# A change to a kernel

A Trainium2 kernel in raw Bass. Each change is traced through the code before it is run; then its result is given, and at the end why.

## The inputs

The reference program's inputs, by name, type and shape:

~~~text
x: float32 [128, 64, 128]
ctx_1024: float32 [128, 64, 128]
L0_xattn_Wk_w: float32 [128, 128]
L0_xattn_Wk_b: float32 [128]
L0_xattn_Wq_w: float32 [128, 128]
L0_xattn_Wq_b: float32 [128]
L0_xattn_Wv_w: float32 [128, 128]
L0_xattn_Wv_b: float32 [128]
L0_xattn_Wo_w: float32 [128, 128]
L0_xattn_Wo_b: float32 [128]
L0_ffn_qweights: int32 [6, 128, 128]
L0_ffn_scales: float32 [6, 128, 8]
L0_ffn_biases: float32 [6, 128]
L0_ffn_lora_a: float32 [6, 32, 128]
L0_ffn_lora_b: float32 [6, 128, 32]
L0_ffn_ln_gamma: float32 [3, 128]
L0_ffn_ln_beta: float32 [3, 128]
~~~

## The kernel

This version passes the check below. Parts that the changes do not touch are left out, as marked.

~~~python
from contextlib import ExitStack
import concourse.bass as bass
from concourse import mybir
F32 = mybir.dt.float32
F16 = mybir.dt.float16
BF16 = mybir.dt.bfloat16
I32 = mybir.dt.int32
ALU = mybir.AluOpType
ACT = mybir.ActivationFunctionType
AX_X = mybir.AxisListType.X
AX_XY = mybir.AxisListType.XY
BATCH, SEQ, D = 128, 64, 128
HEADS = 16
DH = D // HEADS
TOKENS = BATCH * SEQ
P = 128
TILE = P
CHUNK = 512
TPC = CHUNK // TILE
ADJ = 2
BANDS = HEADS // ADJ
NCHUNK = TOKENS // CHUNK
PPC = CHUNK // (2 * SEQ)
GROUPS = 4
# ... lines 25 to 29 left out
NLIN = 6
# ... lines 31 to 34 left out
ROW_BQ, ROW_BK, ROW_BV, ROW_BO = 0, 1, 2, 3
ROW_BL = 4
ROW_GAMMA = ROW_BL + NLIN
ROW_BETA = ROW_GAMMA + NBLK
NROWS = ROW_BETA + NBLK
BIAS_ROWS = [ROW_BV, ROW_BO, ROW_BL, ROW_BL + 2, ROW_BL + 4]
STAGES = 8
EARLY = {0: (12, 3), 1: (13, 3), 2: (15, 0), 3: (16, 0), 4: (16, 2)}
FIRST_STEP = 5
def build(nc, x, ctx_in, wk, bk, wq, bq, wv, bv, wo, bo, qw, qs, qb, la, lb, gamma, beta, out):
# ... lines 45 to 49 left out
    k_dram = nc.dram_tensor("k_parts", [NCHUNK, P, 2, CHUNK], F16, kind="Internal").ap()
    with ExitStack() as es:
        def sb(name, shape, dt=F32):
            return es.enter_context(nc.sbuf_tensor(name, shape, dt))
        def ps(name, shape, dt=F32):
            return es.enter_context(nc.psum_tensor(name, shape, dt))
        def sem(name):
            return es.enter_context(nc.semaphore(name))
        ident = sb("ident", [P, P])
# ... lines 59 to 71 left out
        cols = sb("cols", [P, NROWS])
# ... lines 73 to 76 left out
        bias3 = sb("bias3", [P, P], BF16)
        bias3_h = sb("bias3_h", [P, P], BF16)
        pick = sb("pick", [P, NROWS], BF16)
        pick_a = sb("pick_a", [P, NROWS])
        pick_row = sb("pick_row", [P, len(BIAS_ROWS), P], BF16)
        w_deq = sb("w_deq", [P, NLIN, P])
# ... lines 83 to 88 stand in the diff
        agg = sb("agg", [P, 4, TPC])
        neg2mean = sb("neg2mean", [P, TPC])
        veps4 = sb("veps4", [P, TPC])
        half_rstd = sb("half_rstd", [P, TPC])
        rstd = sb("rstd", [P, TPC])
        nmr = sb("nmr", [P, TPC])
        xln = sb("xln", [P, TPC, D])
        xln_t = sb("xln_t", [P, CHUNK])
        ctx_tr = [sb(f"ctx_tr{i}", [P, CHUNK]) for i in range(2)]
        parts = [sb(f"parts{i}", [P, 2, 2, CHUNK], F16) for i in range(2)]
        k_stack = [sb(f"k_stack{i}", [P, GROUPS, CHUNK], F16) for i in range(2)]
        q_stack = [sb(f"q_stack{i}", [P, GROUPS, SLOTS, CHUNK], F16) for i in range(2)]
        v_diag = [sb(f"v_diag{i}", [P, PPC * HEADS * 32]) for i in range(2)]
        negmax = [sb(f"negmax{i}", [P, SEQ], BF16) for i in range(2)]
        probs = [sb(f"probs{i}", [P, BANDS, SEQ, ADJ]) for i in range(4)]
        zsum = [sb(f"zsum{i}", [P, SEQ]) for i in range(2)]
        rz = [sb(f"rz{i}", [P, SEQ]) for i in range(4)]
        att_t = [sb(f"att_t{i}", [P, 2, CHUNK // 2]) for i in range(2)]
# ... lines 107 to 117 stand in the diff
        wo_ps = ps("wo_ps", [P, CHUNK])
        work0 = ps("work0", [P, CHUNK])
        work1 = ps("work1", [P, CHUNK])
        bank = [score_ps[0][:, 0:CHUNK], score_ps[0][:, CHUNK:], score_ps[1][:, 0:CHUNK], score_ps[1][:, CHUNK:],
                att_ps[:, :], wo_ps[:, :], work0[:, :], work1[:, :]]
# ... lines 123 to 126 left out
        s_const = sem("s_const")
# ... lines 128 to 131 left out
        s_wready = sem("s_wready")
        s_pick = sem("s_pick")
        s_deq = sem("s_deq")
        s_lbt_ps = sem("s_lbt_ps")
        s_lbt = sem("s_lbt")
        s_lora = sem("s_lora")
# ... lines 138 to 143 stand in the diff
        s_aggr = sem("s_aggr")
        s_bn = sem("s_bn")
        s_rstd = sem("s_rstd")
# ... lines 147 to 165 left out
        s_shifted = sem("s_shifted")
        s_exp = sem("s_exp")
        s_zsum = sem("s_zsum")
# ... lines 169 to 183 stand in the diff
            return not isinstance(c, int) or 0 <= c < NCHUNK
        def some(count):
            return not isinstance(count, int) or count > 0
        def query0(pair, b):
            return 256 * (pair // 2) + SEQ * (pair % 2) + TILE * b
        def early_steps(c, p, step):
            if isinstance(c, int):
# ... lines 191 to 201 left out
        def steps(eng, body):
# ... lines 203 to 207 left out
            for t in range(14, NCHUNK + STAGES - 1):
                body(t, t % 2)
        def product_bank(i):
            return bank[i % 4][:, P * (i // 4):P * (i // 4 + 1)]
        def layer_bank(i):
            return bank[(4, 5, 3)[i // 2]][:, P * (i % 2):P * (i % 2 + 1)]
        def first_layer_bank(v, t, par):
# ... lines 215 to 228 stand in the diff
            sp.dma_start(x_all[:, 0, :, :], x_t[0]).then_inc(s_xin[0], 16)
            for k, src in (("q", wq), ("k", wk)):
                sp.dma_start(w_in[k][:, :], src).then_inc(s_qk_load, 16)
            sp.dma_start(ctx_sb[0][:, :, :], ctx_t[0]).then_inc(s_ctxin[0], 16)
            for r, src in ((ROW_BQ, bq), (ROW_BK, bk), (ROW_BV, bv), (ROW_BO, bo)):
                sp.dma_start(rows[r:r + 1, :], src.rearrange("(a n) -> a n", a=1)).then_inc(s_row_load, 16)
            sp.dma_start(rows[ROW_BL:ROW_BL + NLIN, :], qb).then_inc(s_row_load, 16)
            sp.dma_start(rows[ROW_GAMMA:ROW_GAMMA + NBLK, :], gamma).then_inc(s_row_load, 16)
            sp.dma_start(rows[ROW_BETA:ROW_BETA + NBLK, :], beta).then_inc(s_row_load, 16)
            sp.dma_start(x_all[:, 1, :, :], x_t[1]).then_inc(s_xin[1], 16)
            for k, src in (("v", wv), ("o", wo)):
                sp.dma_start(w_in[k][:, :], src).then_inc(s_vo_load, 16)
            def chunk(c, par, half):
# ... lines 242 to 249 left out
                if live(c + 2):
                    sp.wait_ge(s_q_lo, c + 3)
                    sp.dma_start(q_dram[c + 2], parts[par][:, 0, :, :].rearrange("f l t -> f (l t)").unsqueeze(1)
                                 .broadcast_to([P, 2, 2 * CHUNK])).then_inc(s_q_out, 16)
                if live(c + 4):
                    if live(c + 2):
                        sp.wait_ge(s_ctx_ps, c + 3)
                    sp.dma_start(ctx_sb[par][:, :, :], ctx_t[c + 4]).then_inc(s_ctxin[par], 16)
                    if not isinstance(c, int) or c >= 0:
                        sp.dma_start(x_all[:, c + 4, :, :], x_t[c + 4]).then_inc(s_xnext[par], 16)
                if live(c + 2):
                    if live(c):
                        sp.wait_ge(s_scores, PPC * (c + 1))
# ... lines 263 to 269 stand in the diff
                        r = ROWS_PER_SLOT * s
                        sp.dma_start(q_stack[par][r:r + ROWS_PER_SLOT, :, s, :], src[s]).then_inc(s_stack[par], 16)
                    sp.wait_ge(s_k_out, 16 * (c + 3))
                    src = k_dram[c + 2].rearrange("(g r) l t -> (r l) g t", g=GROUPS)
                    for a in range(2):
                        sp.dma_start(k_stack[par][a:P:2, :, :], src).then_inc(s_stack[par], 16)
            def step(t, par):
                k = t - 7
                if live(k):
                    sp.wait_ge(p_out, k + 1)
                    sp.dma_start(out_t[k], x_all[:, k, :, :]).then_inc(s_store, 16)
            chunks(sp, chunk)
            steps(sp, step)
            sp.wait_ge(s_store, 16 * NCHUNK)
        @block.gpsimd
        def _(pool):
            nc.gpsimd.memset(ident[:, :], 0.0).then_inc(s_const, 1)
            pool.wait_ge(s_const, 1)
# ... lines 288 to 294 stand in the diff
                    nc.gpsimd.memset(wo_split[:, :, :, :], 0.0).then_inc(s_const, 1)
                    nc.gpsimd.memset(q_stack[0][:, :, :, :].bitcast(F32), 0.0).then_inc(s_const, 1)
                if isinstance(c, int) and c == -1:
                    nc.gpsimd.memset(q_stack[1][:, :, :, :].bitcast(F32), 0.0).then_inc(s_const, 1)
                for p in range(PPC):
                    n = PPC * c + p
# ... lines 301 to 309 left out
                    if p == 1 and live(c + 3):
# ... lines 311 to 323 left out
                        nc.gpsimd.tensor_tensor(veps4[:, :], agg[:, 1, :], agg[:, 3, :], ALU.add).then_inc(s_aggr, 1)
# ... lines 325 to 328 left out
                        nc.gpsimd.tensor_tensor(nmr[:, :], neg2mean[:, :], half_rstd[:, :], ALU.mult)
                        nc.gpsimd.tensor_scalar(rstd[:, :], half_rstd[:, :], 2.0, None, ALU.mult).then_inc(s_nmr, 1)
                    if isinstance(c, int) and c == -1 and p == 1:
                        for i in range(2):
                            nc.gpsimd.memset(v_diag[i][:, :], 0.0).then_inc(s_const, 1)
                    early_steps(c, p, step)
            def norm_scales(b, lo, hi, count):
# ... lines 336 to 344 stand in the diff
                        pool.wait_ge(p_z[3], t - 6)
                    norm_scales(0, 0 if live(t) else TPC, 2 * TPC if live(t - 6) else TPC, t + 1)
                if live(t - 4) or live(t - 2):
                    if live(t - 5):
                        pool.wait_ge(p_z[2], t - 4)
                    if live(t - 3):
                        pool.wait_ge(p_z[1], t - 2)
                    norm_scales(1, 0 if live(t - 4) else TPC, 2 * TPC if live(t - 2) else TPC, t - 1)
                if live(t):
                    if some(t - 1):
                        pool.wait_ge(p_zt[0], t - 1)
# ... lines 356 to 365 stand in the diff
        @block.vector
        def _(dve):
            dve.wait_ge(s_const, 2)
            nc.vector.tensor_copy(ident_bf[:, :], ident[:, :]).then_inc(s_cast, 1)
            nc.vector.tensor_scalar(neg_ident[:, :], ident[:, :], -1.0, None, ALU.mult).then_inc(s_cast, 1)
            def small_weights():
                nc.vector.tensor_tensor(pick_a[:, :], ident[:, 0:NROWS], ident[:, 32:32 + NROWS], ALU.add).then_inc(s_pick, 1)
                dve.wait_ge(s_pick, 1)
                nc.vector.tensor_tensor(pick[:, :], pick_a[:, :], ident[:, 64:64 + NROWS], ALU.add).then_inc(s_pick, 1)
                dve.wait_ge(s_pick, 2)
                for i, r in enumerate(BIAS_ROWS):
                    nc.vector.tensor_copy(pick_row[:, i, :], pick[:, r:r + 1].broadcast_to([P, P])).then_inc(s_pick, 1)
# ... lines 378 to 384 stand in the diff
                dve.wait_ge(s_split, 2)
                nc.vector.tensor_copy(bias3[32:32 + NROWS, :], row_r1[:, :]).then_inc(s_split, 1)
                nc.vector.tensor_copy(row_mid[:, :], row_r1[:, :]).then_inc(s_split, 1)
                dve.wait_ge(s_split, 4)
                nc.vector.tensor_tensor(row_r2[:, :], row_r1[:, :], row_mid[:, :],
                                        ALU.subtract).then_inc(s_split, 1)
                dve.wait_ge(s_split, 5)
                nc.vector.tensor_copy(bias3[64:64 + NROWS, :], row_r2[:, :]).then_inc(s_split, 1)
                dve.wait_ge(s_split, 6)
                nc.vector.tensor_copy(bias3_h[:, :].rearrange("p (h j) -> p h j", j=DH),
                                      bias3[:, :].rearrange("p (j h) -> p h j", j=DH)).then_inc(s_split, 1)
                dve.wait_ge(s_vo_load, 16 * 2)
                wo_cols = w_in["o"][:, :].rearrange("p (j o u) -> p o u j", o=2, u=8)
                for o in range(2):
                    for b in range(2):
                        dst = wo_split[:, o, b, :].rearrange("p (u b j) -> p b u j", u=8, b=2)
                        nc.vector.tensor_copy(dst[:, b], wo_cols[:, o]).then_inc(s_wperm, 1)
            def feed_forward_weights():
                dve.wait_ge(s_fload, 16 * 5)
                nc.vector.tensor_scalar(w_deq[:, :, :], qw_in[:, :, :], 1.0 / 7.5, -1.0, ALU.mult,
                                        ALU.add).then_inc(s_deq, 1)
                dve.wait_ge(s_deq, 1)
                nc.vector.tensor_tensor(
                    w_deq[:, :, :].rearrange("p l (s e) -> p (l s) e", e=GROUP),
                    w_deq[:, :, :].rearrange("p l (s e) -> p (l s) e", e=GROUP),
                    qs_in[:, :, :].rearrange("p l s -> p (l s)").unsqueeze(2).broadcast_to([P, NLIN * NSC, GROUP]),
                    ALU.mult).then_inc(s_deq, 1)
                dve.wait_ge(s_lbt_ps, 2)
                nc.vector.tensor_copy(lb_t[0][:, :], bank[0][:, 0:P]).then_inc(s_lbt, 1)
# ... lines 414 to 435 stand in the diff
                for p in range(PPC):
                    n = PPC * c + p
                    if live(c):
                        dve.wait_ge(s_scores, n + 1)
                        if some(n - 1):
                            dve.wait_ge(s_shifted, n - 1)
                        nc.vector.tensor_reduce(negmax[p % 2][:, :],
                                                score_ps[p % 2][:, :].rearrange("p (h k) -> p k h", k=SEQ),
                                                AX_X, ALU.max, negate=True).then_inc(s_negmax, 1)
# ... lines 445 to 457 left out
                    if live(mc):
                        m = n - 1
                        q = (p - 1) % 2
                        dve.wait_ge(s_exp, m + 1)
                        nc.vector.tensor_reduce(zsum[q][:, :], probs[(p - 1) % 4][:, :, :, :].rearrange("p u k s -> p k u s"),
                                                AX_XY, ALU.add).then_inc(s_zsum, 1)
                        dve.wait_ge(s_zsum, m + 1)
                        nc.vector.reciprocal(rz[(p - 1) % 4][:, :], zsum[q][:, :]).then_inc(s_rz, 1)
                    if p == 3 and live(c - 2):
                        dve.wait_ge(s_wo, c - 1)
# ... lines 468 to 477 stand in the diff
                if isinstance(k, int) and k <= FIRST_STEP:
                    ins.then_inc(p_bn[0], 1)
            def step(t, par):
                if isinstance(t, int) and t <= FIRST_STEP:
                    dve.wait_ge(s_x2, t + 1 if t < FIRST_STEP else NCHUNK)
                if live(t) and isinstance(t, int) and t <= FIRST_STEP:
                    input_stats(t)
                if live(t - 6):
                    dve.wait_ge(p_y[3], t - 5)
                    for i in range(TPC):
# ... lines 488 to 494 stand in the diff
                        ins = nc.vector.bn_stats(st2[1][:, i, :], bank[1][:, TILE * i:TILE * (i + 1)])
                if live(t - 2):
                    dve.wait_ge(p_y[1], t - 1)
                    for i in range(TPC):
# ... lines 499 to 524 stand in the diff
        def _(act):
            def transposed(i):
                act.wait_ge(s_tr, (1, 2, 4)[i])
                nc.scalar.activation(w_t["qkv"[i]][:, :].rearrange("p (h j) -> p h j", j=DH),
                                     bank[i][:, 0:P].rearrange("p (j h) -> p h j", j=DH), ACT.Copy).then_inc(s_wready, 1)
            transposed(0)
            transposed(1)
            def transposed_layers():
                for u in range(NLIN // 2):
                    act.wait_ge(s_lint_ps, u + 1)
# ... lines 535 to 537 left out
            def chunk(c, par, half):
# ... lines 539 to 555 left out
                def normalised_input(k):
                    if live(k):
# ... lines 558 to 560 left out
                        for t in range(TPC):
                            ins = nc.scalar.activation(xln[:, t, :], x_all[:, k, t, :], ACT.Identity,
                                                       bias=nmr[:, t:t + 1], scale=rstd[:, t:t + 1])
# ... lines 564 to 580 left out
                if live(c + 2):
# ... lines 582 to 586 left out
                    nc.scalar.activation(parts[par][:, 0, 0, :], work0[:, :], ACT.Identity,
                                         bias=cols_h[:, ROW_BQ:ROW_BQ + 1]).then_inc(s_q_hi, 1)
                    act.wait_ge(s_q_rest, c + 3)
                    nc.scalar.activation(parts[par][:, 0, 1, :], work0[:, :], ACT.Identity,
                                         bias=cols_h[:, ROW_BQ:ROW_BQ + 1]).then_inc(s_q_lo, 1)
                early_steps(c, 1, step)
                if live(c - 1):
# ... lines 594 to 596 left out
                    nc.scalar.activation(att_t[1 - par][:, :, :].rearrange("p o t -> p (o t)"), att_ps[:, :],
                                         ACT.Copy).then_inc(s_att_t, 1)
                if live(c):
                    exponentials(2)
                if live(c + 2):
                    act.wait_ge(s_k_ps, c + 3)
                    if some(c + 1):
                        act.wait_ge(s_k_out, 16 * (c + 1))
                    nc.scalar.activation(parts[par][:, 1, 0, :], work1[:, :], ACT.Identity,
                                         bias=cols_h[:, ROW_BK:ROW_BK + 1]).then_inc(s_k_hi, 1)
                    act.wait_ge(s_k_rest, c + 3)
# ... lines 608 to 613 stand in the diff
                    exponentials(3)
                if not isinstance(c, int) or c != -1:
                    normalised_input(c + 3)
                if live(c + 1):
                    act.wait_ge(s_v_ps, c + 2)
# ... lines 619 to 625 stand in the diff
                            dst[:, :, 0:4:3, DH * b:DH * (b + 1)],
                            work0[SEQ * b:SEQ * (b + 1), :].rearrange("p (u s j) -> p u s j", s=2, j=DH), ACT.Copy)
# ... lines 628 to 639 stand in the diff
                    if live(k):
                        act.wait_ge(p_zt[v], k + 1)
                        if some(k):
                            act.wait_ge(p_c[v], k)
                        nc.scalar.activation(g[v - 1][:, :], transpose_bank(v, t, par), ACT.Gelu,
                                             bias=cols[:, ROW_BETA + v - 1:ROW_BETA + v],
                                             scale=cols[:, ROW_GAMMA + v - 1:ROW_GAMMA + v]).then_inc(p_g[v], 1)
                if live(t - 6):
# ... lines 648 to 659 stand in the diff
            steps(act, step)
        @block.tensor
        def _(pe):
            pe.wait_ge(s_const, 2)
            pe.wait_ge(s_qk_load, 16 * 2)
            for i, k in enumerate("qk"):
                nc.tensor.transpose(bank[i][:, 0:P], w_in[k][:, :], ident[:, :]).then_inc(s_tr, 1)
            pe.wait_ge(s_wperm, 1)
            nc.tensor.transpose(bank[3][:, 0:NROWS], rows[:, :], ident[0:NROWS, 0:NROWS])
            nc.tensor.transpose(bank[3][:, NROWS:2 * NROWS], rows_h[:, :],
                                ident[0:NROWS, 0:NROWS]).then_inc(s_tr, 1)
            pe.wait_ge(s_wready, 2)
# ... lines 672 to 681 left out
            def low_rank_columns():
                pe.wait_ge(s_fload, 16 * 5)
                lb_cols = lb_in[:, :, :].rearrange("p l r -> p (l r)")
                nc.tensor.transpose(bank[0][:, 0:P], lb_cols[:, 0:P], ident[:, :]).then_inc(s_lbt_ps, 1)
                nc.tensor.transpose(bank[1][0:2 * RANK, 0:P], lb_cols[:, P:], ident[:, :]).then_inc(s_lbt_ps, 1)
            def low_rank_products():
                pe.wait_ge(s_lbt, 2)
                pe.wait_ge(s_wready, 5)
                for i in range(NLIN):
                    r = RANK * (i % 4)
# ... lines 692 to 705 stand in the diff
                    ins = nc.tensor.matmul(wo_ps[:, TILE * t:TILE * (t + 1)], att[:, o, TILE * u:TILE * (u + 1)],
                                           wo_t[:, o, b, :], start=False, stop=o == 1, skip_group_check=True)
                return ins
            def chunk(c, par, half):
                if isinstance(c, int) and c == -1:
                    value_and_output_weights()
                    low_rank_columns()
                for p in range(PPC):
# ... lines 714 to 722 left out
                    if live(mc):
# ... lines 724 to 733 left out
                        for grp in range(GROUPS):
                            for b in range(2):
                                q0, k0 = query0(mp, b), TILE * mp + SEQ * b
                                ins = nc.tensor.matmul(
                                    score_ps[mpar][SEQ * b:SEQ * (b + 1), 256 * grp:256 * (grp + 1)],
                                    k_stack[mb][:, grp, k0:k0 + SEQ], q_stack[mb][:, grp, :, q0:q0 + SEQ],
                                    start=grp % 2 == 0, stop=False, skip_group_check=True)
                        ins.then_inc(s_scores, 1)
                    if live(c):
                        pe.wait_ge(s_negmax, n + 1)
                        for o in range(2):
                            ins = nc.tensor.matmul(score_ps[p % 2][:, CHUNK * o:CHUNK * (o + 1)], ident_bf[:, :],
# ... lines 746 to 751 stand in the diff
                            pe.wait_ge(s_k_lo, c + 2)
                        dst = work1[:, :].rearrange("p (u v b k) -> p u b v k", u=2, v=2, b=2)
                        for t in range(TPC):
                            ins = nc.tensor.transpose(dst[:, t // 2, t % 2], ctx_sb[par][:, t, :], ident[:, :])
                        ins.then_inc(s_ctx_ps, 1)
                    if p == 1 and live(c + 2):
                        pe.wait_ge(s_xln_t, c + 3)
                        nc.tensor.matmul(work0[:, :], w_t["q"][:, :], xln_t[:, :], start=True, stop=False,
                                         skip_group_check=True).then_inc(s_q_ps, 1)
                    if p == 2 and live(c + 2):
                        pe.wait_ge(s_ctx_t, c + 3)
                        nc.tensor.matmul(work1[:, :], w_t["k"][:, :], ctx_tr[par][:, :], start=True, stop=False,
                                         skip_group_check=True).then_inc(s_k_ps, 1)
# ... lines 765 to 786 left out
                    if live(mc):
                        m = n - 2
                        mb = par if p >= 2 else 1 - par
                        pe.wait_ge(s_probs, m + 1)
                        if mp == 0:
# ... lines 792 to 797 stand in the diff
                                    hd = 8 * o + 2 * grp + s
                                    v0 = 32 * (HEADS * mp + hd)
                                    c0 = 256 * o + SEQ * mp
                                    ins = nc.tensor.matmul(
                                        att_ps[32 * grp:32 * (grp + 1), c0:c0 + SEQ], v_diag[mb][:, v0:v0 + 32],
                                        probs[mp][:, hd // ADJ, :, hd % ADJ], start=(mp == 0 and o == 0 and s == 0),
                                        stop=False, skip_group_check=True, tile_position=(0, 32 * grp))
# ... lines 805 to 815 left out
                    if p == 1 and live(c + 2):
                        pe.wait_ge(s_q_hi, c + 3)
                        nc.tensor.matmul(work0[:, :], neg_ident[:, :], parts[par][:, 0, 0, :], start=False, stop=True,
                                         skip_group_check=True).then_inc(s_q_rest, 1)
                    if p == 2 and live(c + 2):
                        pe.wait_ge(s_k_hi, c + 3)
                        nc.tensor.matmul(work1[:, :], neg_ident[:, :], parts[par][:, 1, 0, :], start=False, stop=True,
                                         skip_group_check=True).then_inc(s_k_rest, 1)
                    early_steps(c, p, step)
            def transpose_z(v, k, dst, i=0):
                pe.wait_ge(p_z[v], k + 1)
                for t in range(TPC):
# ... lines 828 to 837 stand in the diff
                    if t == 1:
                        pe.wait_ge(s_k_lo, NCHUNK)
                    elif t == 2:
                        pe.wait_ge(s_v, NCHUNK)
                    elif t == 3:
                        pe.wait_ge(s_exp, PPC * NCHUNK)
                    elif t == FIRST_STEP:
                        pe.wait_ge(s_x2, NCHUNK)
                for v, k in ((3, t - 6), (2, t - 4), (1, t - 2)):
                    if v == 2 and live(t - 7):
                        if live(t - 6):
                            pe.wait_ge(p_h[2], t - 5)
# ... lines 850 to 860 stand in the diff
                        pe.wait_ge(p_h[1], t - 3)
                    transpose_z(2, t - 5, transpose_bank(2, t, par))
                if live(t - 3):
                    transpose_z(1, t - 3, transpose_bank(1, t, par))
                if live(t - 1):
# ... lines 866 to 884 stand in the diff
        "L0_xattn_Wv_b", "L0_xattn_Wo_w", "L0_xattn_Wo_b", "L0_ffn_qweights", "L0_ffn_scales", "L0_ffn_biases",
        "L0_ffn_lora_a", "L0_ffn_lora_b", "L0_ffn_ln_gamma", "L0_ffn_ln_beta"]
def kernel(**inputs):
# ... lines 888 to 901 left out
~~~

## The check

Each version is built for the chip and then run in the instruction-level simulator with its race detector on. The run must end, and the outputs must be finite and agree with the reference within bounds. A version can fail by a data race, a semaphore race, a deadlock, NaN or inf, wrong values, a read of memory that it has not written, or a refusal by the build. The simulator fills memory that was never written with NaN and refuses most reads of bytes that still belong to an earlier tile. The race detector takes semaphore waits and drains, with what follows from them, as order. Queue order serves between TensorE's matmuls and transposes, except in the row-tile case below; on another engine it does not order a compute instruction's write after an earlier compute instruction's read, whatever the distance. It also counts as data races, when nothing orders them, two engines on one PSUM bank and 32-partition quadrant, reads included; two matmuls from different row tiles of one tiling mode into one bank and quadrant; and two Pool instructions in which different Q7 cores both read or both write the same 16 partitions, the cores being counted from each operand's start partition. A wait on an engine's compute instruction covers its earlier compute instructions. Most reads of SBUF or PSUM bytes last written under another tensor's name are refused, padding included.

## Change 1, to the kernel above

~~~diff
--- before.py
+++ after.py
@@ -83,6 +83,14 @@
         w_eff = sb("w_eff", [P, NLIN, P])
         lb_t = [sb("lb_t0", [P, P]), sb("lb_t1", [2 * RANK, P])]
         lin_t = sb("lin_t", [P, NLIN, P])
+        centre = sb("centre", [P, P])
+        fold = sb("fold", [P, 3])
+        neg_last = sb("neg_last", [P, P])
+        one_col = sb("one_col", [P, 1])
+        res_cols = sb("res_cols", [P, 2])
+        seed_sum = sb("seed_sum", [P, 2])
+        seed_mean = sb("seed_mean", [P, 2])
+        seed = sb("seed", [P, 2, P])
         x_all = sb("x_all", [P, NCHUNK, TPC, D])
         ctx_sb = [sb(f"ctx_sb{i}", [P, TPC, D]) for i in range(2)]
         stats = sb("stats", [P, TPC, 6])
@@ -107,11 +115,11 @@
         st2 = [sb(f"st2_{i}", [P, 2 * TPC, 6]) for i in range(2)]
         ag2 = [sb(f"ag2_{i}", [P, 4, 2 * TPC]) for i in range(2)]
         ve2 = [sb(f"ve2_{i}", [P, 2 * TPC]) for i in range(2)]
-        nm2 = [sb(f"nm2_{i}", [P, 2 * TPC]) for i in range(2)]
+        nm2 = sb("nm2", [P, TPC])
         rs2 = [sb(f"rs2_{i}", [P, 2 * TPC]) for i in range(2)]
-        nmr2 = [sb(f"nmr2_{i}", [P, 2 * TPC]) for i in range(2)]
+        nmr2 = sb("nmr2", [P, TPC])
         z = [[sb(f"z{v}_{i}", [P, TPC, D]) for i in range(2 if v == 0 else 1)] for v in range(4)]
-        h = [[sb(f"h{v}_{i}", [P, CHUNK]) for i in range(2 if v < 3 else 1)] for v in range(4)]
+        h = [[sb(f"h{v}_{i}", [P, CHUNK]) for i in range(2)] for v in range(3)]
         g = [sb(f"g{i}", [P, CHUNK]) for i in range(3)]
         score_ps = [ps(f"score_ps{i}", [P, HEADS * SEQ]) for i in range(2)]
         att_ps = ps("att_ps", [P, CHUNK])
@@ -138,6 +146,10 @@
         s_weff = sem("s_weff")
         s_lint_ps = sem("s_lint_ps")
         s_lint = sem("s_lint")
+        s_fold = sem("s_fold")
+        s_neg_last = sem("s_neg_last")
+        s_seed_ps = sem("s_seed_ps")
+        s_seed = sem("s_seed")
         s_xin = [sem(f"s_xin{i}") for i in range(3)]
         s_xnext = [sem(f"s_xnext{i}") for i in range(2)]
         s_ctxin = [sem(f"s_ctxin{i}") for i in range(2)]
@@ -169,15 +181,16 @@
         s_rz = sem("s_rz")
         s_probs = sem("s_probs")
         s_pv = sem("s_pv")
-        p_bn, p_mv, p_st, p_rs, p_nmr = ([sem(f"p_{w}{b}") for b in range(2)] for w in ("bn", "mv", "st", "rs", "nmr"))
+        p_bn, p_mv, p_st, p_rs = ([sem(f"p_{w}{b}") for b in range(2)] for w in ("bn", "mv", "st", "rs"))
+        p_nmr = sem("p_nmr")
         p_z0 = sem("p_z0_scaled")
         p_z = [sem(f"p_z{v}") for v in range(4)]
         p_zt = [sem(f"p_zt{v}") for v in range(4)]
-        p_h = [sem(f"p_h{v}") for v in range(4)]
+        p_h = [sem(f"p_h{v}") for v in range(3)]
+        p_seed2, p_seed3 = sem("p_seed2"), sem("p_seed3")
         p_g = [sem(f"p_g{v}") for v in range(4)]
         p_y = [sem(f"p_y{v}") for v in range(4)]
         p_c = [sem(f"p_c{v}") for v in range(4)]
-        p_ht = sem("p_ht")
         p_out = sem("p_out")
         s_store = sem("s_store")
         def live(c):
@@ -215,14 +228,16 @@
             if v == 1 and isinstance(t, int) and t < FIRST_STEP:
                 return bank[6 if t == 2 else 2]
             return bank[(5 if par else 2) if v == 1 else 3 - v]
-        def last_bank(par):
-            return bank[2 if par else 5]
+        def by_token(bank_ap):
+            return bank_ap.rearrange("p (t d) -> p t d", t=TPC)
+        def seed_rows(v):
+            return seed[:, v - 2, :].unsqueeze(1).broadcast_to([P, TPC, P])
         def transpose_bank(v, t, par):
             if isinstance(t, int) and t < FIRST_STEP:
                 return bank[3]
-            return (None, last_bank(par), bank[4], bank[3])[v]
+            return (None, bank[2 if par else 5], bank[4], bank[3])[v]
         def second_layer_bank(v, t):
-            return bank[6] if isinstance(t, int) and t < FIRST_STEP else (None, bank[4], bank[3], bank[6])[v]
+            return bank[6] if isinstance(t, int) and t < FIRST_STEP else (None, bank[4], bank[3])[v]
         block = es.enter_context(nc.Block())
         @block.sync
         def _(sp):
@@ -263,7 +278,7 @@
                     sp.wait_ge(s_k_lo, c + 3)
                     sp.dma_start(k_dram[c + 2], parts[par][:, 1, :, :]).then_inc(s_k_out, 16)
                     if isinstance(c, int) and c < 0:
-                        sp.wait_ge(s_const, c + 8)
+                        sp.wait_ge(s_const, c + 10)
                     sp.wait_ge(s_q_out, 16 * (c + 3))
                     src = q_dram[c + 2].rearrange("(g s j) a (l t) -> s (j a l) g t", g=GROUPS, s=SLOTS, l=2)
                     for s in range(SLOTS):
@@ -288,7 +303,10 @@
             nc.gpsimd.affine_select(out=ident[:, :], in_=ident[:, :], compare_op=ALU.not_equal, fill=1.0, base=0,
                                     pattern=[[-1, P]], channel_multiplier=1).then_inc(s_const, 1)
             nc.gpsimd.memset(minus_half[:, :], -0.5).then_inc(s_const, 1)
-            pool.wait_ge(s_const, 3)
+            nc.gpsimd.memset(one_col[:, :], 1.0).then_inc(s_const, 1)
+            pool.wait_ge(s_const, 2)
+            nc.gpsimd.tensor_scalar(centre[:, :], ident[:, :], -1.0 / D, None, ALU.add).then_inc(s_const, 1)
+            pool.wait_ge(s_const, 5)
             def chunk(c, par, half):
                 if isinstance(c, int) and c == -2:
                     nc.gpsimd.memset(bias3[:, :], 0.0).then_inc(s_const, 1)
@@ -336,9 +354,9 @@
                 pool.wait_ge(p_st[b], count)
                 nc.gpsimd.tensor_tensor(rs2[b][:, lo:hi], ve2[b][:, lo:hi], minus_half[:, lo:hi],
                                         ALU.pow).then_inc(p_rs[b], 1)
-                pool.wait_ge(p_rs[b], count)
-                nc.gpsimd.tensor_tensor(nmr2[b][:, lo:hi], nm2[b][:, lo:hi], rs2[b][:, lo:hi],
-                                        ALU.mult).then_inc(p_nmr[b], 1)
+                if b == 0 and lo == 0:
+                    pool.wait_ge(p_rs[0], count)
+                    nc.gpsimd.tensor_tensor(nmr2[:, :], nm2[:, :], rs2[0][:, 0:TPC], ALU.mult).then_inc(p_nmr, 1)
             def step(t, par):
                 if live(t) or live(t - 6):
                     if live(t - 7):
@@ -356,10 +374,10 @@
                     nc.gpsimd.tensor_tensor(z[0][par][:, :, :], x_all[:, t, :, :],
                                             rs2[0][:, 0:TPC].unsqueeze(2).broadcast_to([P, TPC, D]),
                                             ALU.mult).then_inc(p_z0, 1)
-                    pool.wait_ge(p_nmr[0], t + 1)
+                    pool.wait_ge(p_nmr, t + 1)
                     pool.wait_ge(p_z0, t + 1)
                     nc.gpsimd.tensor_tensor(z[0][par][:, :, :], z[0][par][:, :, :],
-                                            nmr2[0][:, 0:TPC].unsqueeze(2).broadcast_to([P, TPC, D]),
+                                            nmr2[:, :].unsqueeze(2).broadcast_to([P, TPC, D]),
                                             ALU.add).then_inc(p_z[0], 1)
             chunks(pool, chunk)
             steps(pool, step)
@@ -378,7 +396,7 @@
                 dve.wait_ge(s_row_load, 16 * 7)
                 nc.vector.tensor_copy(rows_h[:, :].rearrange("p (h j) -> p h j", j=DH),
                                       rows[:, :].rearrange("p (j h) -> p h j", j=DH)).then_inc(s_wperm, 1)
-                dve.wait_ge(s_const, 5)
+                dve.wait_ge(s_const, 7)
                 nc.vector.tensor_copy(bias3[0:NROWS, :], rows[:, :]).then_inc(s_split, 1)
                 dve.wait_ge(s_split, 1)
                 nc.vector.tensor_tensor(row_r1[:, :], rows[:, :], bias3[0:NROWS, :], ALU.subtract).then_inc(s_split, 1)
@@ -414,22 +432,56 @@
                 nc.vector.tensor_copy(lb_t[1][:, :], bank[1][0:2 * RANK, 0:P]).then_inc(s_lbt, 1)
                 dve.wait_ge(s_deq, 2)
                 dve.wait_ge(s_lora, NLIN)
-                for i in range(NLIN):
-                    nc.vector.tensor_tensor(w_eff[:, i, :], product_bank(i), w_deq[:, i, :],
-                                            ALU.add).then_inc(s_weff, 1)
-            def combine(k, bn_done, step_done, used, done, st, ag, ve, nm):
-                dve.wait_ge(bn_done, k + 1)
-                nc.vector.tensor_tensor(ag[:, 0, :], st[:, :, 1], st[:, :, 4], ALU.add)
+                nc.vector.tensor_tensor(w_eff[:, 0, :], product_bank(0), w_deq[:, 0, :], ALU.add).then_inc(s_fold, 1)
+                nc.vector.tensor_tensor(w_eff[:, 1, :], product_bank(1), w_deq[:, 1, :], ALU.add).then_inc(s_weff, 1)
+                dve.wait_ge(s_fold, 1)
+                nc.vector.tensor_reduce(fold[:, 0:1], w_eff[:, 0, :], AX_X, ALU.add).then_inc(s_fold, 1)
+                nc.vector.tensor_tensor(w_eff[:, 2, :], product_bank(2), w_deq[:, 2, :], ALU.add).then_inc(s_weff, 1)
+                dve.wait_ge(s_fold, 2)
+                dve.wait_ge(s_wready, 3)
+                nc.vector.tensor_tensor(fold[:, 1:2], cols[:, ROW_BL:ROW_BL + 1], fold[:, 0:1],
+                                        ALU.subtract).then_inc(s_fold, 1)
+                nc.vector.tensor_tensor(w_eff[:, 3, :], product_bank(3), w_deq[:, 3, :], ALU.add).then_inc(s_weff, 1)
+                dve.wait_ge(s_fold, 3)
+                nc.vector.tensor_scalar(fold[:, 2:3], fold[:, 1:2], 1.0 / D, None, ALU.mult).then_inc(s_fold, 1)
+                nc.vector.tensor_tensor(w_eff[:, 4, :], product_bank(4), w_deq[:, 4, :], ALU.add).then_inc(s_weff, 1)
+                nc.vector.tensor_tensor(w_eff[:, 5, :], product_bank(5), w_deq[:, 5, :], ALU.add).then_inc(s_weff, 1)
+                dve.wait_ge(s_fold, 4)
+                nc.vector.tensor_scalar(w_eff[:, 0, :], w_eff[:, 0, :], fold[:, 2:3], None,
+                                        ALU.add).then_inc(s_weff, 1)
+            def first_layer_seeds():
+                nc.vector.tensor_scalar(res_cols[:, 0:1], cols[:, ROW_BL + 1:ROW_BL + 2], -1.0, None, ALU.add)
+                nc.vector.tensor_tensor(res_cols[:, 1:2], cols[:, ROW_BL + 3:ROW_BL + 4], cols[:, ROW_BL + 5:ROW_BL + 6],
+                                        ALU.add).then_inc(s_seed, 1)
+                dve.wait_ge(s_seed_ps, 1)
+                raw = att_ps[:, 0:2 * P].rearrange("p (v d) -> p v d", v=2)
+                nc.vector.tensor_reduce(seed_sum[:, :], raw, AX_X, ALU.add).then_inc(s_seed, 1)
+                dve.wait_ge(s_seed, 2)
+                nc.vector.tensor_scalar(seed_mean[:, :], seed_sum[:, :], -1.0 / D, None, ALU.mult).then_inc(s_seed, 1)
+                dve.wait_ge(s_seed, 3)
+                for v in range(2):
+                    ins = nc.vector.tensor_scalar(seed[:, v, :], raw[:, v, :], seed_mean[:, v:v + 1], None, ALU.add)
+                ins.then_inc(s_seed, 1)
+            def combine(b, lo, hi, k, mean_free):
+                st, ag, ve = st2[b][:, lo:hi, :], ag2[b][:, :, lo:hi], ve2[b][:, lo:hi]
+                dve.wait_ge(p_bn[b], k + 1)
+                if some(k):
+                    dve.wait_ge(p_rs[b], k)
                 nc.vector.scalar_tensor_tensor(ag[:, 1, :], st[:, :, 2], EPS * D, st[:, :, 5], ALU.add, ALU.add)
-                nc.vector.tensor_tensor(ag[:, 2, :], st[:, :, 1], st[:, :, 4], ALU.subtract).then_inc(step_done, 1)
-                dve.wait_ge(step_done, 2 * k + 1)
-                if some(k):
-                    dve.wait_ge(used, k)
-                nc.vector.scalar_tensor_tensor(ag[:, 3, :], ag[:, 2, :], 0.25, ag[:, 2, :], ALU.mult, ALU.mult)
-                nc.vector.tensor_scalar(nm[:, :], ag[:, 0, :], -0.5, None, ALU.mult).then_inc(step_done, 1)
-                dve.wait_ge(step_done, 2 * k + 2)
-                nc.vector.scalar_tensor_tensor(ve[:, :], ag[:, 1, :], 1.0 / D, ag[:, 3, :], ALU.mult,
-                                               ALU.add).then_inc(done, 1)
+                if mean_free:
+                    nc.vector.tensor_tensor(ag[:, 3, :], st[:, :, 1], st[:, :, 1], ALU.mult).then_inc(p_mv[b], 1)
+                    dve.wait_ge(p_mv[b], k + 1)
+                else:
+                    if some(k):
+                        dve.wait_ge(p_nmr, k)
+                    nc.vector.tensor_tensor(ag[:, 2, :], st[:, :, 1], st[:, :, 4], ALU.subtract)
+                    nc.vector.tensor_tensor(ag[:, 0, 0:TPC], st[:, 0:TPC, 1], st[:, 0:TPC, 4], ALU.add).then_inc(p_mv[0], 1)
+                    dve.wait_ge(p_mv[0], 2 * k + 1)
+                    nc.vector.scalar_tensor_tensor(ag[:, 3, :], ag[:, 2, :], 0.25, ag[:, 2, :], ALU.mult, ALU.mult)
+                    nc.vector.tensor_scalar(nm2[:, :], ag[:, 0, 0:TPC], -0.5, None, ALU.mult).then_inc(p_mv[0], 1)
+                    dve.wait_ge(p_mv[0], 2 * k + 2)
+                nc.vector.scalar_tensor_tensor(ve, ag[:, 1, :], 1.0 / D, ag[:, 3, :], ALU.mult,
+                                               ALU.add).then_inc(p_st[b], 1)
             def chunk(c, par, half):
                 if isinstance(c, int) and c == -2:
                     small_weights()
@@ -468,10 +520,9 @@
                         nc.vector.tensor_tensor(x_all[:, c - 2, :, :],
                                                 wo_ps[:, :].rearrange("p (t d) -> p t d", t=TPC),
                                                 x_all[:, c - 2, :, :], ALU.add).then_inc(s_x2, 1)
+                    if isinstance(c, int) and c == 0 and p == 0:
+                        first_layer_seeds()
                     early_steps(c, p, step)
-            def batch_stats(b, lo, hi, count):
-                combine(count - 1, p_bn[b], p_mv[b], p_nmr[b], p_st[b], st2[b][:, lo:hi, :], ag2[b][:, :, lo:hi],
-                        ve2[b][:, lo:hi], nm2[b][:, lo:hi])
             def input_stats(k):
                 for i in range(TPC):
                     ins = nc.vector.bn_stats(st2[0][:, i, :], x_all[:, k, i, :])
@@ -488,7 +539,7 @@
                         ins = nc.vector.bn_stats(st2[0][:, TPC + i, :], bank[0][:, TILE * i:TILE * (i + 1)])
                     ins.then_inc(p_bn[0], 1)
                 if live(t) or live(t - 6):
-                    batch_stats(0, 0 if live(t) else TPC, 2 * TPC if live(t - 6) else TPC, t + 1)
+                    combine(0, 0 if live(t) else TPC, 2 * TPC if live(t - 6) else TPC, t, not live(t))
                 if live(t - 4):
                     dve.wait_ge(p_y[2], t - 3)
                     for i in range(TPC):
@@ -499,26 +550,29 @@
                         ins = nc.vector.bn_stats(st2[1][:, TPC + i, :], first_layer_bank(1, t, par)[:, TILE * i:TILE * (i + 1)])
                 if live(t - 4) or live(t - 2):
                     ins.then_inc(p_bn[1], 1)
-                    batch_stats(1, 0 if live(t - 4) else TPC, 2 * TPC if live(t - 2) else TPC, t - 1)
+                    combine(1, 0 if live(t - 4) else TPC, 2 * TPC if live(t - 2) else TPC, t - 2, True)
                 if not isinstance(t, int) or (t >= FIRST_STEP and live(t + 1)):
                     input_stats(t + 1)
-                for v, k in ((3, t - 7), (2, t - 5), (1, t - 3)):
+                if live(t - 7):
+                    k = t - 7
+                    dve.wait_ge(p_c[3], k + 1)
+                    nc.vector.tensor_tensor(x_all[:, k, :, :], by_token(bank[6]), x_all[:, k, :, :],
+                                            ALU.add).then_inc(p_out, 1)
+                for v, k in ((2, t - 5), (1, t - 3)):
                     if live(k):
                         q = (par - 2 * v - 1) % 2
                         dve.wait_ge(p_c[v], k + 1)
-                        if v == 3:
-                            if some(k):
-                                dve.wait_ge(p_ht, k)
-                        elif some(k - 1):
-                            dve.wait_ge(p_h[v + 1], k - 1)
-                        nc.vector.scalar_tensor_tensor(h[v][0 if v == 3 else q][:, :], second_layer_bank(v, t),
-                                                       cols[:, ROW_BL + 2 * v - 1:ROW_BL + 2 * v],
+                        if v == 1 and some(k - 1):
+                            dve.wait_ge(p_h[2], k - 1)
+                        nc.vector.scalar_tensor_tensor(h[v][q][:, :], second_layer_bank(v, t), res_cols[:, v - 1:v],
                                                        h[v - 1][q][:, :], ALU.add, ALU.add).then_inc(p_h[v], 1)
-                if live(t - 7):
-                    k = t - 7
-                    dve.wait_ge(p_ht, k + 1)
-                    nc.vector.tensor_tensor(x_all[:, k, :, :], last_bank(par).rearrange("p (t d) -> p t d", t=TPC),
-                                            x_all[:, k, :, :], ALU.add).then_inc(p_out, 1)
+                if live(t - 3):
+                    if isinstance(t, int) and t == 3:
+                        dve.wait_ge(s_seed, 4)
+                        dve.wait_ge(s_exp, PPC * NCHUNK)
+                    if live(t - 4):
+                        dve.wait_ge(p_z[2], t - 3)
+                    nc.vector.tensor_copy(by_token(bank[1]), seed_rows(2)).then_inc(p_seed2, 1)
             chunks(dve, chunk)
             steps(dve, step)
         @block.scalar
@@ -608,6 +662,9 @@
                     nc.scalar.activation(parts[par][:, 1, 1, :], work1[:, :], ACT.Identity,
                                          bias=cols_h[:, ROW_BK:ROW_BK + 1]).then_inc(s_k_lo, 1)
                 if isinstance(c, int) and c == -1:
+                    act.wait_ge(s_wready, 3)
+                    nc.scalar.activation(neg_last[:, :], cols[:, ROW_BL + 5:ROW_BL + 6].broadcast_to([P, P]), ACT.Copy,
+                                         scale=-1.0).then_inc(s_neg_last, 1)
                     transposed_layers()
                 early_steps(c, 2, step)
                 if live(c):
@@ -619,7 +676,7 @@
                     if live(c - 1):
                         act.wait_ge(s_pv, PPC * c)
                     elif isinstance(c, int) and c == -1:
-                        act.wait_ge(s_const, 9)
+                        act.wait_ge(s_const, 11)
                     for b in range(2):
                         dst = v_diag[1 - par][SEQ * b:SEQ * (b + 1), :].rearrange("p (u a e) -> p u a e", a=4, e=16)
                         ins = nc.scalar.activation(
@@ -628,12 +685,12 @@
                     ins.then_inc(s_v, 1)
                 early_steps(c, 3, step)
             def normalise(v, k, b, lo, count, src):
-                act.wait_ge(p_nmr[b], count)
+                act.wait_ge(p_rs[b], count)
                 if some(k):
                     act.wait_ge(p_zt[v], k)
                 for t in range(TPC):
-                    ins = nc.scalar.activation(z[v][0][:, t, :], src[:, TILE * t:TILE * (t + 1)], ACT.Identity,
-                                               bias=nmr2[b][:, lo + t:lo + t + 1], scale=rs2[b][:, lo + t:lo + t + 1])
+                    ins = nc.scalar.activation(z[v][0][:, t, :], src[:, TILE * t:TILE * (t + 1)], ACT.Copy,
+                                               scale=rs2[b][:, lo + t:lo + t + 1])
                 ins.then_inc(p_z[v], 1)
             def step(t, par):
                 for v, k in ((3, t - 7), (2, t - 5), (1, t - 3)):
@@ -648,12 +705,19 @@
                     normalise(3, t - 6, 0, TPC, t + 1, bank[0])
                 if live(t - 4):
                     normalise(2, t - 4, 1, 0, t - 1, bank[1])
+                if live(t - 5):
+                    if isinstance(t, int) and t == FIRST_STEP:
+                        act.wait_ge(s_seed, 4)
+                    if live(t - 6):
+                        act.wait_ge(p_z[3], t - 5)
+                    nc.scalar.activation(by_token(bank[0]), seed_rows(3), ACT.Copy).then_inc(p_seed3, 1)
                 if live(t - 1):
                     k = t - 1
                     act.wait_ge(p_zt[0], k + 1)
                     if some(k - 1):
                         act.wait_ge(p_h[1], k - 1)
-                    nc.scalar.activation(h[0][(par - 1) % 2][:, :], bank[7], ACT.Copy).then_inc(p_h[0], 1)
+                    nc.scalar.activation(h[0][(par - 1) % 2][:, :], bank[7], ACT.Identity,
+                                         bias=one_col[:, :]).then_inc(p_h[0], 1)
                 if live(t - 2):
                     normalise(1, t - 2, 1, TPC, t - 1, first_layer_bank(1, t, par))
             chunks(act, chunk)
@@ -692,14 +756,22 @@
                     nc.tensor.matmul(product_bank(i), lb_t[i // 4][r:r + RANK, :], la_in[i // 4][r:r + RANK, :],
                                      start=True, stop=True).then_inc(s_lora, 1)
             def transpose_layers(u):
-                pe.wait_ge(s_weff, 2 * u + 2)
-                for i in (2 * u, 2 * u + 1):
-                    ins = nc.tensor.transpose(layer_bank(i), w_eff[:, i, :], ident[:, :])
-                ins.then_inc(s_lint_ps, 1)
+                pe.wait_ge(s_weff, NLIN)
+                pe.wait_ge(s_const, 5)
+                nc.tensor.matmul(layer_bank(2 * u), w_eff[:, 2 * u, :], centre[:, :], start=True, stop=True)
+                nc.tensor.transpose(layer_bank(2 * u + 1), w_eff[:, 2 * u + 1, :], ident[:, :]).then_inc(s_lint_ps, 1)
             def bias_rows(dst, which, head_major=False):
                 src = (bias3_h if head_major else bias3)[:, :]
                 src = src.unsqueeze(1).broadcast_to([P, TPC, P])
                 nc.tensor.matmul(dst, pick_row[:, which, :], src, start=True, stop=False, skip_group_check=True)
+            def first_layer_rows():
+                pe.wait_ge(s_neg_last, 1)
+                pe.wait_ge(s_lint, NLIN)
+                for v in range(2):
+                    ins = nc.tensor.matmul(att_ps[:, P * v:P * (v + 1)], pick_row[:, 3 + v, :], bias3[:, :], start=v == 0,
+                                           stop=v == 0, skip_group_check=True)
+                nc.tensor.matmul(att_ps[:, P:2 * P], neg_last[:, :], lin_t[:, 4, :], start=False, stop=True,
+                                 skip_group_check=True).then_inc(s_seed_ps, 1)
             def project_out(t, att):
                 b, u = t % 2, t // 2
                 for o in range(2):
@@ -746,6 +818,8 @@
                                                    negmax[p % 2][:, :].unsqueeze(1).broadcast_to([P, 8, SEQ]),
                                                    start=False, stop=True, skip_group_check=True)
                         ins.then_inc(s_shifted, 1)
+                    if isinstance(c, int) and c == 0 and p == 0:
+                        first_layer_rows()
                     if p == 0 and live(c + 2):
                         pe.wait_ge(s_ctxin[par], 16 * (half + 2))
                         if some(c + 2):
@@ -792,6 +866,8 @@
                             pe.wait_ge(s_v, mc + 1)
                             if some(mc):
                                 pe.wait_ge(s_att_t, mc)
+                            else:
+                                pe.wait_ge(s_seed, 4)
                         for o in range(2):
                             for s in range(2):
                                 for grp in range(4):
@@ -828,10 +904,10 @@
                     ins = nc.tensor.transpose(dst[:, TILE * t:TILE * (t + 1)], z[v][i][:, t, :], ident[:, :])
                 ins.then_inc(p_zt[v], 1)
             def first_layer(v, hk, dst):
-                bias_rows(dst, 1 + v)
                 for t in range(TPC):
                     ins = nc.tensor.matmul(dst[:, TILE * t:TILE * (t + 1)], hk[:, TILE * t:TILE * (t + 1)],
-                                           lin_t[:, 2 * v - 2, :], start=False, stop=True, skip_group_check=True)
+                                           lin_t[:, 2 * v - 2, :], start=v == 1 and t == 0, stop=True,
+                                           skip_group_check=True)
                 ins.then_inc(p_y[v], 1)
             def step(t, par):
                 if isinstance(t, int):
@@ -850,11 +926,15 @@
                         transpose_z(3, t - 7, transpose_bank(3, t, par))
                     if live(k):
                         pe.wait_ge(p_h[v - 1], k + 1)
-                        if v > 1 or (isinstance(t, int) and t <= FIRST_STEP):
+                        if v == 3:
+                            pe.wait_ge(p_seed3, k + 1)
+                        elif v == 2:
+                            pe.wait_ge(p_seed2, k + 1)
+                        elif isinstance(t, int) and t <= FIRST_STEP:
                             if some(k):
-                                pe.wait_ge(p_z[v], k)
-                        elif live(t - 8):
-                            pe.wait_ge(p_out, t - 7)
+                                pe.wait_ge(p_z[1], k)
+                        elif live(t - 4):
+                            pe.wait_ge(p_g[1], t - 3)
                         first_layer(v, h[v - 1][(par - 2 * v) % 2], first_layer_bank(v, t, par))
                 if live(t - 5):
                     if live(t - 4):
@@ -866,19 +946,27 @@
                     if some(t - 1):
                         pe.wait_ge(p_h[0], t - 1)
                     transpose_z(0, t - 1, bank[7], 1 - par)
-                for v, k in ((3, t - 7), (2, t - 5), (1, t - 3)):
+                if live(t - 7):
+                    k = t - 7
+                    pe.wait_ge(p_h[2], k + 1)
+                    if some(k):
+                        pe.wait_ge(p_out, k)
+                    for i in range(TPC):
+                        nc.tensor.matmul(bank[6][:, TILE * i:TILE * (i + 1)],
+                                         h[2][1 - par][:, TILE * i:TILE * (i + 1)], ident[:, :], is_transpose=True,
+                                         start=i == 0, stop=False, skip_group_check=True)
+                    pe.wait_ge(p_g[3], k + 1)
+                    for i in range(TPC):
+                        ins = nc.tensor.matmul(bank[6][:, TILE * i:TILE * (i + 1)], g[2][:, TILE * i:TILE * (i + 1)],
+                                               lin_t[:, 5, :], start=False, stop=True, skip_group_check=True)
+                    ins.then_inc(p_c[3], 1)
+                for v, k in ((2, t - 5), (1, t - 3)):
                     if live(k):
                         pe.wait_ge(p_g[v], k + 1)
                         if some(k):
                             pe.wait_ge(p_h[v], k)
                         nc.tensor.matmul(second_layer_bank(v, t), lin_t[:, 2 * v - 1, :], g[v - 1][:, :], start=True,
                                          stop=True).then_inc(p_c[v], 1)
-                if live(t - 7):
-                    pe.wait_ge(p_h[3], t - 6)
-                    for i in range(TPC):
-                        ins = nc.tensor.transpose(last_bank(par)[:, TILE * i:TILE * (i + 1)],
-                                                  h[3][0][:, TILE * i:TILE * (i + 1)], ident[:, :])
-                    ins.then_inc(p_ht, 1)
             chunks(pe, chunk)
             steps(pe, step)
 _INS = ["x", "ctx_1024", "L0_xattn_Wk_w", "L0_xattn_Wk_b", "L0_xattn_Wq_w", "L0_xattn_Wq_b", "L0_xattn_Wv_w",
~~~

### Trace

1. The hunks in order.
 - SBUF: adds `centre`, `fold`, `neg_last`, `one_col`, `res_cols`, `seed_sum`, `seed_mean` and `seed`; `nm2` and `nmr2` become single; `h[3]` goes.
 - Semaphores: adds `s_fold`, `s_neg_last`, `s_seed_ps`, `s_seed`, `p_seed2` and `p_seed3`; `p_nmr` becomes single; `p_ht` and `p_h[3]` go.
 - Banks: `last_bank` goes; banks 0 and 1 receive seeds; bank 6 takes the last output.
 - SP and Pool: `s_const` thresholds move by 2; Pool writes `one_col` and `centre`; `norm_scales` forms `nmr2` only for input lanes.
 - DVE: folds a bias into `w_eff[:, 0, :]`, makes seeds, rewrites `combine` with `mean_free`, writes bank 1 seeds, and adds bank 6 into `x_all`.
 - ACT: `neg_last`, normalise by scale only, bank 0 seeds, and `one_col` as bias.
 - PE: centred layer matmuls, `first_layer_rows`, first layers onto seeds, and the h transpose plus last layer in bank 6.

2. `s_const`. Pool now increments for ident memset, affine_select, `minus_half`, `one_col` and `centre`: 5 where there were 3. Thresholds 5, c + 8 and 9 became 7, c + 10 and 11. Each moves by 2. `centre` reads `ident` after `wait_ge(s_const, 2)`. Ident's increments are 1 and 2, and a third or fourth increment comes from the same queue later. The wait for 2 can therefore be met only with the affine_select counted, by a wait that covers earlier Pool work. Closed.

3. Weight fold. `s_fold` goes 1 (w_eff 0), 2 (row sum), 3 (difference) and 4 (scaled), with a wait before each use. `s_weff` gets layers 1 to 5, which makes 5, then the final in-place add makes 6 = NLIN, which PE waits for. Values: h[0] is z+1 and sum(z)=0, so (W + f)(z + 1) with f = (b - rowsum)/D gives Wz + rowsum + b - rowsum = Wz + b. `matmul(w_eff, centre)` gives W^T(I - 1/D), so its output has mean zero. The algebra holds.

4. Do the seed waits close a cycle? PE at c=0, p=0 waits `s_neg_last` 1 and `s_lint` 6, both produced by ACT in c=-1. DVE `s_seed` goes 1, 2, 3, 4 with waits of 2 and 3, and `s_seed_ps` comes from PE. The first attention product waits `s_seed` 4 before overwriting att_ps. In `first_layer_rows`, v=0 clears bank 4's bits and v=1 overwrites its own columns; the third matmul adds. No cycle appears.

5. Do first layers 2 and 3 accumulate on the seed with `start=False`? The Trainium skill's PSUM page says that ScalarE and VectorE writes leave the bits alone, and that a matmul without first_mm adds where the bit is set. Score matmuls in banks 0 and 1 write 256 columns for each grp over both 64-row halves; grp 0 and 2 clear, and grp 1 and 3 set the rest. The ident_bf matmul then covers all 512 columns. No later printed matmul clears banks 0 and 1. Bits stay set, so the seed is added to.

6. Seed order. DVE step t writes bank 1 for k=t-3 after `wait_ge(p_z[2], t - 3)`, and PE step t+1 waits `p_seed2` for k+1 = t-2, which is that step's increment. ACT writes bank 0 after `p_z[3]` reaches t-5, and PE at t+1 waits `p_seed3` for t-4. Both counts agree: at t=3 the first p_seed2 is 1, and PE at t=4 waits 1.

7. Bank 6 at t=7: PE waits `p_h[2]` 1, transposes with start at i=0, then waits `p_g[3]` and adds g's product on set bits. DVE waits `p_c[3]` 1 and adds into x_all. The next step waits `p_out`. Every DVE/PE pair is ordered.

8. `combine` for b=0, steady form. In steps with live(t), `mean_free` is False. The second mean instruction increments `p_mv[0]` to 2k+1, and the nm2 instruction to 2k+2, with waits of 2k+1 and 2k+2. At k=0 this gives 1, 2; at k=7, 15, 16; at k=15, 31, 32. NCHUNK = 8192/512 = 16, so after t=15 the semaphore stands at 32.

9. `combine` for b=1 is always called with True. Each call adds one to `p_mv[1]`, with k=t-2 from 0, and the wait is k+1. At t=2 the wait is for 1 and met by 1; at t=20, k=18, the wait is for 19 and met by the nineteenth. Closed for b=1.

10. `combine` for b=0 in the tail. At t=16 live(t) is false and live(t-6)=live(10) is true, so the call is `combine(0, TPC, 2*TPC, 16, True)`. Does the same count hold? The code is `tensor_tensor(ag[:, 3, :], st[:, :, 1], st[:, :, 1], ALU.mult).then_inc(p_mv[b], 1)` then `dve.wait_ge(p_mv[b], k + 1)`, a wait for 17. The semaphore is already 32 before this multiply. The wait passes at once, and the multiply's own increment would be the 33rd.

11. What follows is `scalar_tensor_tensor(ve, ag[:, 1, :], 1.0 / D, ag[:, 3, :], ...)`. It reads ag row 3, written by the instruction directly in front, and row 1, written two in front. No other wait stands between: `p_bn` and `p_rs` waits precede both writes. The Trainium skill's VectorE page states that the DRAIN does not make a same-engine read-after-write safe and that AWS's compiler treats such a pair as needing a semaphore. At t=17 to 21 the wait asks for 18 to 22 against 33 to 37, equally empty. The removed version used 2k+1 and 2k+2 uniformly, two increments every step, so the tail was closed there.

12. Could a later chain order it anyway? The wait is the only edge from the multiply's completion to the `ve` read. `p_st` is incremented by the reader itself, and all of `p_rs`, `p_z[3]` come after it. Nothing orders the pair.

13. Other places. ag and ve WAR against the previous step closes by `p_rs[b] >= k`, nm2's reuse by `p_nmr >= k`. Variance in the mean-free form: even and odd means are opposite, so their half difference squared equals st[1] squared. Operands are fp32 on PSUM, legal for DVE and ACT.

14. Weighing: no cycle, unwritten read or wrong algebra appears before the tail. The access on `ag2_0` rows 1 and 3 at t=16 lacks order on every schedule, since the semaphore value is past the threshold by count. The detector should report a data race there; wrong values would only be the silicon consequence.

Verdict before the run: it fails with a data race (chance of passing: 4 in 100).

### Result

The version failed with a data race.

~~~text
RaceCondition: Single-core race (core 0)
READ(ag2_0) without proper synchronization with prior op WRITE(ag2_0) which is DVE instruction #710, but this READ is only synchronized with DVE instructions through #709.
Prior Instruction I-1812 : DVE TensorScalarPtr wait:S[p_rs0]>=16 out=[dt.float32@ag2_0_set+12:[[32, 128], [1, 4]]] in=[dt.float32@st2_0_set+26:[[48, 128], [6, 4]], 0.00128, dt.float32@st2_0_set+29:[[48, 128], [6, 4]]] op0=AluOpType.add reverse0=False op1=AluOpType.add reverse1=False apply_transpose=False is_tensor_scalar_addr=False is_scalar_tensor_tensor=True is_tensor_tensor_scan=False negate_second_output=False 
Current Instruction I-1815 : DVE TensorScalarPtr wait:S[p_mv0]>=17 out=[dt.float32@ve2_0_set+4:[[8, 128], [1, 4]]] in=[dt.float32@ag2_0_set+12:[[32, 128], [1, 4]], 0.0078125, dt.float32@ag2_0_set+28:[[32, 128], [1, 4]]] op0=AluOpType.mult reverse0=False op1=AluOpType.add reverse1=False apply_transpose=False is_tensor_scalar_addr=False is_scalar_tensor_tensor=True is_tensor_tensor_scan=False negate_second_output=False  update:S[p_st0]++1
~~~

## Trying a fix

Steps 10 and 11 found this: I-1815 waits `p_mv0` >= 17, already passed at 32, and reads `ag2_0` row 1, written by DVE #710 (I-1812). A repair must count 2 * NCHUNK earlier increments for `b == 0`, so t=16 waits for 33; `b == 1` keeps `k + 1`.

~~~diff
--- before.py
+++ after.py
@@ -471,5 +471,5 @@
                 if mean_free:
                     nc.vector.tensor_tensor(ag[:, 3, :], st[:, :, 1], st[:, :, 1], ALU.mult).then_inc(p_mv[b], 1)
-                    dve.wait_ge(p_mv[b], k + 1)
+                    dve.wait_ge(p_mv[b], k + 1 if b else NCHUNK + k + 1)
                 else:
                     if some(k):
~~~

For `b == 0` the mean-free branch runs only at t=16 to 21, so the wait asks for 33 to 38, exactly the value each multiply leaves. It covers that multiply and the row 1 write in front of it. No deadlock arises, as every counted increment precedes its wait on DVE. The remaining risk is a tail fault past t=16 that this race hid; the printed bank and seed waits close there, so it weighs little. Chance of passing: 90 in 100.

The patched version passed the check.

The run confirms that the race is gone and that the seeds, the weight fold, bank 6 and the tail steps pass the check with it; the patched version was not run on a chip. The patch cures the fault: at t=16 to 21 the wait needs the multiply's own increment, with no order beyond what the `ve` read needs. It gives up no part of the change. No second place for this slip shows in the printed lines.

## Why change 1 failed

The deciding rule is in the check: order comes from waits and drains, and a wait whose threshold can be reached without the increment of a write, or of a later instruction of its engine, orders nothing after that write. Before the change every step added two to `p_mv[0]`. The Trainium skill's VectorE page says that one intervening DVE op removes the stale read, which would spare row 1, the row the message names, but row 3 is written directly in front and likely reads stale on a chip (not run).

The trace in hindsight. The verdict of the trace was right. Steps 8, 10 and 11 decided it. Step 9 is false in "at t=20, k=18, the wait is for 19 and met by the nineteenth": the last b=1 call is at t=19 with k=17, waiting for 18, since `live(t - 4)` ends at t=19. Its conclusion for b=1 stands. The patched version, which changes only this wait, settles that the seeds, the weight fold and bank 6 pass the check. Step 5 rested partly on printed matmuls only, as some lines are left out.

To carry over. When one semaphore is shared by two branches that increment it a different number of times per step, carry its running value across the switch and check that each wait after it on which an access rests needs an increment that covers the write before it.
